# A change to a kernel

A Trainium2 kernel in raw Bass. Each change is traced through the code before it is run; then its result is given, and at the end why.

## The inputs

From the reference program:

~~~python
kernel_name = 'mk_decoder_preln_d1_seqx_r4_30eed7'
~~~

The reference program's inputs, by name, type and shape:

~~~text
x: float32 [8, 256, 256]
ctx_1024: float32 [8, 256, 256]
L0_attn_w1: float32 [256, 256]
L0_attn_w2: float32 [256, 256]
L0_attn_w3: float32 [256, 256]
L0_attn_conv_w: float32 [256, 1, 3]
L0_attn_conv_b: float32 [256]
L0_attn_A_w: float32 [512, 256]
L0_attn_A_b: float32 [512]
L0_attn_B_w: float32 [512, 256]
L0_attn_B_b: float32 [512]
L0_attn_C_w: float32 [256, 512]
L0_attn_C_b: float32 [256]
L0_attn_D_w: float32 [256, 256]
L0_attn_D_b: float32 [256]
L0_attn_dl_w: float32 [512, 256]
L0_attn_dl_b: float32 [512]
L0_xattn_WQ: float32 [256, 256]
L0_xattn_bQ: float32 [256]
L0_xattn_WK: float32 [256, 256]
L0_xattn_bK: float32 [256]
L0_xattn_WV: float32 [256, 256]
L0_xattn_bV: float32 [256]
L0_xattn_WO: float32 [256, 256]
L0_xattn_bO: float32 [256]
L0_ffn_router_w: float32 [8, 256]
L0_ffn_w1: float32 [8, 256, 1024]
L0_ffn_w2: float32 [8, 1024, 256]
~~~

## The kernel

This version passes the check below. Parts that the changes do not touch are left out, as marked.

~~~python
from contextlib import ExitStack
import concourse.bass as bass
from concourse import mybir
F32 = mybir.dt.float32
F32R = mybir.dt.float32r
BF16 = mybir.dt.bfloat16
F16 = mybir.dt.float16
U32 = mybir.dt.uint32
ALU = mybir.AluOpType
ACT = mybir.ActivationFunctionType
AX = mybir.AxisListType
P = 128
B, L, D = 8, 256, 256
N = B * L
DC = D // P
NT = N // P
BLK = 512
TPB = BLK // P
# ... lines 19 to 21 left out
HEADS, HD = 16, 16
SCALE = 1.0 / HD ** 0.5
E, K, FF = 8, 2, 1024
FC = FF // P
CAP = int(1.25 * N * K / E) + 1
ST = 6
SP_ = -(-CAP // (ST * 4)) * 4
# ... lines 29 to 33 left out
NEG = -1e30
VP = 2 * HD
MIX = {}
# ... lines 37 to 53 left out
    def sb(name, shape, dt=F32):
        return ctx.enter_context(nc.sbuf_tensor(f"{prefix}_{name}", shape, dt))
# ... lines 56 to 58 left out
def ge(eng, sem, value):
    if value > 0:
        eng.wait_ge(sem, value)
class Chain:
    def __init__(self, eng, sem):
        self.eng, self.sem, self.n = eng, sem, 0
    def step(self, ins):
        self.n += 1
        ins.then_inc(self.sem, 1)
    def settled(self):
        self.eng.wait_ge(self.sem, self.n)
def split_product(pe, out, parts, first=True, last=True):
    n = 0
    for (lh, ll), (rh, rl) in parts:
        for a, b in ((lh, rh), (lh, rl), (ll, rh)):
            mm = pe.matmul(out, a, b, start=first and n == 0, stop=last and n == 3 * len(parts) - 1)
            n += 1
    return mm
def variance_and_mean(dve, own, ve_sem, st, mom, ve, s):
# ... lines 78 to 80 left out
    own.settled()
    own.step(dve.tensor_scalar(mom[:, 0, s], mom[:, 1, s], 0.5, None, ALU.mult))
    own.step(dve.scalar_tensor_tensor(mom[:, 2, s], mom[:, 2, s], 0.25, mom[:, 2, s], ALU.mult, ALU.mult))
    own.step(dve.tensor_scalar(mom[:, 3, s], mom[:, 3, s], 1.0 / D, EPS, ALU.mult, ALU.add))
    own.settled()
    dve.tensor_tensor(ve[:, s], mom[:, 2, s], mom[:, 3, s], ALU.add).then_inc(ve_sem, 1)
def constants(nc, ctx):
# ... lines 88 to 94 stand in the diff
    pool.memset(c["mhalf"][:, :], -0.5).then_inc(S["zero"], 1)
    pool.memset(c["ident"][:, :], 0.0).then_inc(S["zero"], 1)
    pool.wait_ge(S["zero"], 2)
    pool.affine_select(out=c["ident"][:, :], in_=c["ident"][:, :], compare_op=ALU.not_equal, fill=1.0, base=0,
                       pattern=[[-1, P]], channel_multiplier=1).then_inc(S["ident"], 1)
# ... lines 100 to 117 stand in the diff
HIGH_ORDER = ("w1", "dl_w", "A_w", "B_w", "D_w", "WQ", "w2")
LOW_VECTOR = ("w1", "dl_w", "A_w", "B_w", "D_w")
LOW_GPSIMD = ("WQ", "w2")
PAIRS = ("Q", "T", "D", "W1", "W2", "TC", "W3", "K", "V", "C", "TQ")
def mixer_and_projections(nc, sems, c, x_sb, bo, a, disp, qd, kd, vd):
    with ExitStack() as ctx:
        sb, pb = memory(ctx, nc, "m")
        S = sems["m"]
# ... lines 126 to 150 left out
        vf = sb("vf", [P, TPB, HEADS * VP])
        banks = [pb(f"bank{n}", [P, BLK]) for n in range(8)]
        def weights(name, k, m0, m):
            at, _, out = MIX[name]
            s = slice(at + k * out + m0, at + k * out + m0 + m)
            return wh[:, s], wl[:, s]
        def columns(name):
            at, kc, out = MIX[name]
# ... lines 159 to 172 left out
        def pair(i, name, n):
            return banks[4 + 2 * ((len(PAIRS) * i + PAIRS.index(name)) % 2) + n]
# ... lines 175 to 181 stand in the diff
            @block.sync
            def _(sp):
                def weight(name, sem):
                    at, kc, out = MIX[name]
                    src = a["L0_xattn_" + name] if name in ("WQ", "WK", "WV") else a["L0_attn_" + name]
                    sp.dma_start(stage[:, at:at + kc * out].rearrange("p (k o) -> p k o", k=kc),
                                 src.rearrange("(k p) o -> p k o", p=P)).then_inc(S[sem], 16)
# ... lines 189 to 193 left out
                def load_context(i):
                    ge(sp, S["cT"], DC * i)
                    sp.dma_start(cin[:, :, :], rows(a["ctx_1024"], i)).then_inc(S["c_in"], 16)
                def store(i, dst, sem, done):
                    sp.wait_ge(S[done], DC * (i + 1))
                    for e in range(2):
                        for n, part in enumerate((qkh, qkh, qkl) if dst is qd else (qkh, qkl, qkh)):
                            sp.dma_start(dst.rearrange("(k e s q) n -> e s q k n", k=DC, e=2, s=3)[e, n][:, :, i * BLK:(i + 1) * BLK],
                                         part[64 * e:64 * e + 64, :, :].bitcast(F32)).then_inc(S[sem], 16)
                def store_v(i):
                    sp.wait_ge(S["vf"], 2 * (i + 1))
                    sp.dma_start(vd[i * BLK:(i + 1) * BLK, :].rearrange("(t p) v -> p t v", p=P), vf[:, :, :]).then_inc(S["v_st"], 16)
                load_x(0)
                weight("w1", "in_w1")
                for dst, src in ((cw, a["L0_attn_conv_w"].rearrange("(k p) t -> p k t", p=P)), (cb, a["L0_attn_conv_b"])):
                    sp.dma_start(dst[:], src).then_inc(S["in_conv"], 16)
# ... lines 210 to 212 left out
                for dst, src in ((dlb, a["L0_attn_dl_b"]), (Ab, a["L0_attn_A_b"]), (Bb, a["L0_attn_B_b"]),
                                 (Cb, a["L0_attn_C_b"]), (Db, a["L0_attn_D_b"])):
                    sp.dma_start(dst[:], src).then_inc(S["in_bias"], 16)
# ... lines 216 to 225 left out
                for dst, src in ((bq, a["L0_xattn_bQ"]), (bk, a["L0_xattn_bK"]), (bv[:, 0:D], a["L0_xattn_bV"].to_broadcast([P, D])),
                                 (bv[:, D:2 * D], a["L0_xattn_bV"].to_broadcast([P, D])),
                                 (bo, a["L0_xattn_bO"].to_broadcast([P, D]))):
                    sp.dma_start(dst[:, :], src).then_inc(S["in_rest"], 16)
                for i in range(NBLK + 2):
# ... lines 231 to 237 left out
                    if i == 1:
                        sp.wait_ge(S["blank"], 1)
# ... lines 240 to 242 left out
                sp.wait_ge(S["q_st"], 96 * NBLK)
                sp.wait_ge(S["k_st"], 96 * NBLK)
                sp.wait_ge(S["v_st"], 16 * NBLK)
                sp.wait_ge(S["blanked"], 16 * E)
            @block.gpsimd
            def _(pool):
# ... lines 249 to 260 left out
                def low(name, out, src, high, high_sem, n, count):
                    pool.wait_ge(S[high_sem], count)
                    pool.tensor_tensor(out[:, n, :], src, high[:, n, :].bitcast(F32), ALU.subtract).then_inc(S[name], 1)
# ... lines 264 to 276 left out
                for i in range(NBLK + 2):
# ... lines 278 to 284 left out
                    if i == 0:
                        low_weights(("w2", "w3"))
                        power(3, ve1, rstd1, slice(2 * TPB, NT))
                        split_done(pool, "D_w")
# ... lines 289 to 295 stand in the diff
                    if now:
                        g_low(i, 1)
# ... lines 298 to 307 left out
            def _(act):
                def high_weights(names, sem):
                    first, last = columns(names[0]).start, columns(names[-1]).stop
                    act.wait_ge(S[sem[0]], sem[1])
                    act.activation(wh[:, first:last], stage[:, first:last], ACT.Copy).then_inc(S["wh"], 1)
                def normed(i):
                    act.wait_ge(S["off1"], 1 if i == 1 else 2)
                    ge(act, S["xT"], DC * i)
                    ge(act, S["qT"], DC * (i - 2))
                    for t in range(TPB):
                        n = TPB * i + t
                        act.activation(xn[:, t, :], tile(n), ACT.Identity, bias=off1[:, n:n + 1], scale=rstd1[:, n:n + 1])\
                            .then_inc(S["xn"], 1)
                def x_high(i):
                    for k in range(DC):
                        act.wait_ge(S["xT"], DC * i + k + 1)
                        ge(act, S["v"], 2 * (i - 1))
                        act.activation(xbh[:, k, :], pair(i - 1, "T", k)[:, :], ACT.Copy).then_inc(S["xh"], 1)
                def before_conv(i, m):
# ... lines 327 to 329 left out
                    src = pair(i - 1, "W1", m)[:, :]
                    act.activation(ypad[:, m, :, 1:L + 1], src.rearrange("p (b l) -> p b l", b=2), ACT.Copy)
                    act.activation(cv[:, m, :], src, ACT.Identity, bias=cb[:, m:m + 1], scale=cw[:, m, 1:2]).then_inc(S["tap"], 1)
# ... lines 333 to 336 left out
                def s_high(i, m):
# ... lines 338 to 340 left out
                    act.activation(sh[:, m, :], cv[:, m, :], ACT.Copy).then_inc(S["sh"], 1)
# ... lines 342 to 482 left out
            def _(pe):
                def turn(out, src, sem, each=None):
                    for k in range(DC):
                        for t in range(TPB):
                            if each and k == 0:
                                pe.wait_ge(S[each[0]], each[1] + t + 1)
                            mm = pe.transpose(out[k][:, t * P:(t + 1) * P], src[:, t, k * P:(k + 1) * P], c["ident"][:, :])
# ... lines 490 to 543 left out
                def w3(i):
# ... lines 545 to 548 left out
                    for n in range(2):
                        for j in range(2):
# ... lines 551 to 562 left out
                            mm = pe.matmul(out, *parts[-1], start=False, stop=True, skip_group_check=True)
# ... lines 564 to 571 left out
                def values(i):
                    ge(pe, S["x_out"], 2 * i)
                    pe.wait_ge(S["dx"], DC * (i + 1))
                    for n in range(2):
                        for j in range(2):
                            tok = slice((2 * n + j) * P, (2 * n + j + 1) * P)
                            mm = split_product(pe, pair(i, "V", n)[:, j * D:(j + 1) * D],
# ... lines 579 to 627 left out
            def _(dve):
# ... lines 629 to 685 left out
                    dve.scalar_tensor_tensor(e[:, n % 2, :], ring("A", m)[:, :], Ab[:, m:m + 1], e[:, n % 2, :],
                                             ALU.add, ALU.mult).then_inc(S["ring"], 1)
# ... lines 688 to 708 left out
                def summed(i, m):
# ... lines 710 to 714 left out
                    for b in range(2):
                        s = slice(b * L, (b + 1) * L)
                        src = pair(i, "C", m)[:, s]
# ... lines 718 to 723 left out
                def normed(i):
                    dve.wait_ge(S["rstd"], i + 4)
                    dve.wait_ge(S["xT"], DC * upto(i + 3))
                    for t in range(TPB):
                        n = TPB * i + t
                        dve.tensor_scalar(xn[:, t, :], tile(n), mom2[:, 0, n:n + 1], rstd2[:, n:n + 1],
                                          ALU.subtract, ALU.mult).then_inc(S["xn2"], 1)
# ... lines 731 to 738 left out
                def value(i, n):
# ... lines 740 to 743 left out
                    for s in range(2):
                        ins = dve.tensor_tensor(v_rows(n, s), v_heads(pair(i, "V", n), s), v_heads(bv, s), ALU.add)
# ... lines 746 to 848 left out
def attention_route_experts(nc, sems, c, x_sb, bo, wo_w, router_w, qd, kd, vd, md, disp, w1, w2, out):
    W1 = DC * FF
    W2 = FC * D
    HU = 2 * FC
    TU = 2 * DC
    FG = E * FC
    TOK, E0, DW, WS = D, D + 1, D + 2, D + 3
    GR = 2 * B
    NS = 3 * GR
# ... lines 858 to 864 stand in the diff
        A, S, R, F = sems["a"], sems["w"], sems["r"], sems["f"]
        x3 = sb("x3", [P, NT, XW])
        rw, wo = sb("rw", [P, DC, E]), sb("wo", [P, DC, D])
        st, mom = sb("st", [P, TPB, 6]), sb("mom", [P, 4, TPB])
        ve, rstd, off = sb("ve", [P, TPB]), sb("rstd", [P, TPB]), sb("off", [P, TPB])
        xt = sb("xt", [P, DC, BLK])
        m8, i8 = sb("m8", [P, TPB, 8]), sb("i8", [P, TPB, 8], U32)
        ef, hot = sb("ef", [P, K, TPB]), sb("hot", [P, K, TPB, E])
        both = sb("both", [P, NT, E], BF16)
        tmp, rank = sb("tmp", [P, K, TPB, E]), sb("rank", [P, K, TPB])
# ... lines 875 to 882 left out
        with ExitStack() as early:
            sba, pba = memory(early, nc, "a")
# ... lines 885 to 895 stand in the diff
        rows = [sb(f"rows{n}", [SP_, ST, XW]) for n in range(2)]
        ws, wm, to = sb("ws", [SP_, 2, ST]), sb("wm", [SP_, ST]), sb("to", [SP_, 3, ST], U32)
        xh = [sb(f"xh{n}", [P, DC, SLOTS], F32R) for n in range(2)]
        xl = [sb(f"xl{n}", [P, DC, SLOTS], F32R) for n in range(2)]
        th, v = sb("th", [P, 2, HALF]), sb("v", [P, 4, HALF])
        hh, hl = sb("hh", [P, 3, SLOTS], F32R), sb("hl", [P, 3, SLOTS], F32R)
# ... lines 902 to 908 stand in the diff
            return m[:, :].rearrange("p (k f) -> p k f", k=DC)[:, :, f * P:(f + 1) * P]
        def w2_piece(m, f):
            return m[:, f * D:(f + 1) * D]
        def half(n):
            return slice(n * HALF, (n + 1) * HALF)
        def due(t, offset):
            i, r = divmod(t - offset, 12)
            return i if r == 0 and 0 <= i < NBLK else None
# ... lines 917 to 919 left out
        with nc.Block(no_gpsimd_drain=True) as block:
            @block.sync
            def _(sp):
                def lay(g):
                    b, k = divmod(g, 2)
                    ge(sp, A["st"], 3 * (g - ITEMS + 1))
                    for m, src in ((q3[g % ITEMS], qd), (k3[g % ITEMS], kd)):
                        rows = src.rearrange("(k e s r p) n -> k e (s r) p n", k=DC, e=2, s=3, r=HD)
                        for e in range(2):
# ... lines 929 to 936 stand in the diff
                        sp.dma_start(q3[g % ITEMS][at:at + 2, :, :].bitcast(F32),
                                     md.rearrange("(g n e p) t -> g e n p t", n=2, e=2, p=4)[g, e]).then_inc(A[f"m_in{g % 2}"], 16)
                def values(b):
                    ge(sp, A["pv"], 6 * (b - 1))
                    sp.dma_start(v32[b % 2][:, :, :], vd[b * L:(b + 1) * L, :].rearrange("(t p) v -> p t v", p=P))\
# ... lines 942 to 954 left out
                def store_base(i):
                    sp.wait_ge(S["base"], i + 1)
# ... lines 957 to 959 left out
                sp.wait_ge(A["minus"], 2 * ITEMS)
# ... lines 961 to 963 left out
                sp.dma_start(rw[:, :, :], router_w.rearrange("(k p) e -> p k e", p=P)).then_inc(S["rw"], 16)
                for h in range(2):
                    for j in range(4):
                        at = 2 * HD * j + HD * h
                        src = wo_w.rearrange("(k h j v) d -> h j v k d", k=DC, h=2, j=4)[h, j]
                        sp.dma_start(wo[at:at + HD, :, :], src).then_inc(S["rw"], 16)
# ... lines 970 to 985 left out
                sp.wait_ge(R["sent"], 16 * K * NT)
# ... lines 987 to 992 left out
            def _(pool):
                def with_bias(i):
                    m = x_sb[:, i * TPB * D:(i + 1) * TPB * D].rearrange("p (t d) -> p t d", d=D)
                    pool.tensor_tensor(m, m, bo[:, :].unsqueeze(1).to_broadcast([P, TPB, D]), ALU.add).then_inc(S["xb"], 1)
# ... lines 997 to 999 left out
                def base(i):
                    pool.wait_ge(S["x3"], TPB * (i + 1))
                    m = x_sb[:, i * TPB * D:(i + 1) * TPB * D].rearrange("p (t d) -> p t d", d=D)
                    pool.tensor_tensor(m, m, x3[:, i * TPB:(i + 1) * TPB, 0:D], ALU.add).then_inc(S["base"], 1)
                def scatter(i, n):
                    t, k = divmod(n, K)
                    t += i * TPB
                    if n == 0:
                        pool.wait_ge(S["tok"], 1)
                        pool.wait_ge(R["si"], i + 1)
                        pool.wait_ge(R["wr"], 3 * (i + 1))
                    pool.indirect_dma_start(
                        out=disp, out_offset=bass.IndirectOffsetOnAxis(ap=si[:, k, t:t + 1], axis=0),
                        in_=x3[:, t, :], in_offset=None,
                        bounds_check=E * SLOTS - 1, oob_is_err=False).then_inc(R["sent"], 16)
                def low_w1(e, f):
                    pool.wait_ge(F["w1h"], FC * e + f + 1)
                    pool.tensor_tensor(w1_piece(w1l, f), w1_piece(s1[e % 2], f), w1_piece(w1h, f).bitcast(F32), ALU.subtract)\
                        .then_inc(F["w1l"], 1)
# ... lines 1019 to 1033 left out
                        in_=y[e % 2][:, t, :], in_offset=None, bounds_check=N + SLOTS - 1, oob_is_err=True,
                        compute_op=ALU.add).then_inc(F["added"], 16)
                for m in k3:
# ... lines 1037 to 1046 stand in the diff
                    with_bias(i)
                for t in range(END):
                    if due(t, BOTH) is not None:
# ... lines 1050 to 1057 stand in the diff
                low(0)
                for e in range(E):
                    for f in range(FC):
                        g = FC * e + f
                        if g + 1 < FG:
                            low(g + 1)
                        if e + 1 < E:
# ... lines 1065 to 1067 left out
                for t in range(ST):
                    give(E - 1, t)
                pool.wait_ge(F["added"], 16 * ST * E)
            @block.scalar
            def _(act):
                def exps(n):
# ... lines 1074 to 1086 stand in the diff
                    act.wait_ge(S["xT"], 2 * i + j + 1)
                    ge(act, S["lg"], i)
                    act.activation(xt[:, :, j * L:(j + 1) * L], bank0[:, :].rearrange("p (k t) -> p k t", k=DC), ACT.Copy)\
                        .then_inc(S["xt"], 1)
                def ratio(i):
                    act.wait_ge(R["d"], i + 1)
                    ge(act, R["wr"], 3 * i)
                    act.activation(ex[:, :], d[:, :], ACT.Exp).then_inc(R["ex"], 1)
                def high_w1(e, f):
                    act.wait_ge(F[f"s1_{e % 2}"], 16 * (e // 2 + 1))
                    ge(act, F["h"], HU * (e - 1) + 2 * f + 2)
                    act.activation(w1_piece(w1h, f), w1_piece(s1[e % 2], f), ACT.Copy).then_inc(F["w1h"], 1)
                def turned(e, n):
                    f, k = divmod(n, DC)
                    act.wait_ge(F["T"], TU * e + n + 1)
                    ge(act, F["h"], HU * (e - 1))
                    act.activation(xh[e % 2][:, k, half(f)], tb[n % 2][:, 0:HALF], ACT.Copy).then_inc(F["xh"], 1)
# ... lines 1104 to 1107 left out
                def high(n):
# ... lines 1109 to 1111 left out
                    act.activation(hh[:, g % 3, half(u)], v[:, n % 4, :], ACT.Copy).then_inc(F["hh"], 1)
                def result(e, t):
                    if t < 2:
                        act.wait_ge(F["y"], 2 * e + 1)
                    else:
                        act.wait_ge(F["r"], FC * (e + 1))
                    act.wait_ge(F["ws"], e + 1)
# ... lines 1119 to 1140 stand in the diff
                    silu(n)
                for n in (0, 1):
                    high(n)
                for e in range(E):
                    for f in range(FC):
                        g = FC * e + f
# ... lines 1147 to 1151 left out
                        if e + 1 < E:
                            high_w1(e + 1, f)
                            if f in (3, 4):
                                turned(e + 1, 2 * (f - 3))
                                turned(e + 1, 2 * (f - 3) + 1)
                    for t in (0, 1, 4, 5):
                        result(e, t)
            @block.tensor
# ... lines 1160 to 1175 stand in the diff
                        pe.wait_ge(A[f"laid{g % ITEMS}"], LAID * (g // ITEMS + 1))
                    q, kx = q3[g % ITEMS], k3[g % ITEMS]
                    todo = [(p, e) for p in (range(4) if s == 0 else (2 * s - 2, 2 * s - 1)) for e in range(2)]
                    for n, (p, e) in enumerate(todo):
                        rows, keys = slice(64 * e, 64 * e + 3 * HD), P if s == 0 else L
                        tok = slice(0, P) if s == 0 else slice(P, L)
                        at = e * 4 * P + (p if s == 0 else p % 2) * keys
                        mm = pe.matmul(sbank[:, at:at + keys], q[rows, p, tok], kx[rows, p, 0:keys], start=False,
# ... lines 1184 to 1198 stand in the diff
                        pe.wait_ge(A[f"m_in{g % 2}"], 32 * (g // 2 + 1))
                    q, kx = q3[g % ITEMS], k3[g % ITEMS]
                    for p, e in heads(g, s):
                        rows = slice(64 * e, 64 * e + 3 * HD + 2)
                        tok = slice(P, L) if s == 2 else slice(0, L)
                        key = slice(P, L) if s == 2 else slice(0, P)
                        w = P if s == 2 else L
                        at = e * 4 * P + (p if s == 2 else p % 2) * w
                        mm = pe.matmul(tbank[:, at:at + w], kx[rows, p, key], q[rows, p, tok], start=False, stop=True,
                                       skip_group_check=True)
                    mm.then_inc(A["st"], 1)
                def weigh(n):
                    g, s = divmod(n, 3)
                    b, k = divmod(g, 2)
                    pe.wait_ge(A["exp"], n + 1)
# ... lines 1214 to 1245 stand in the diff
                    pe.wait_ge(A["o"], 2 * b + 2)
                    if b % 2 == 0:
# ... lines 1248 to 1250 left out
                    for t in range(2):
                        for k in range(DC):
                            at = (b % 2) * L + t * P
                            mm = pe.matmul(bank0[:, t * D:(t + 1) * D], ot[:, k, at:at + P], wo[:, k, :],
                                           start=k == 0, stop=k == DC - 1)
                    mm.then_inc(S["y"], 1)
                def x3_turn(i, j):
# ... lines 1258 to 1262 left out
                    for k in range(DC):
                        for t in range(2):
                            mm = pe.transpose(bank0[:, k * L + t * P:k * L + (t + 1) * P],
                                              x3[:, TPB * i + 2 * j + t, k * P:(k + 1) * P], c["ident"][:, :])
# ... lines 1267 to 1273 stand in the diff
                        for k in range(DC):
                            mm = pe.matmul(lb[:, t * E:(t + 1) * E], xt[:, k, t * P:(t + 1) * P], rw[:, k, :],
                                           start=k == 0, stop=k == DC - 1)
# ... lines 1277 to 1283 stand in the diff
                        t0 = max(n + 1 - TPB * i, 0)
                        pe.matmul(own[:, t0:TPB, :], c["onesb"][:, :],
                                  both[:, n, :].unsqueeze(1).to_broadcast([P, TPB - t0, E]),
                                  start=n == 0, stop=False, skip_group_check=True)
                    pe.matmul(own, c["before"][:, :], both[:, TPB * i:TPB * (i + 1), :], start=False, stop=True,
                              skip_group_check=True).then_inc(R["rb"], 1)
                def turn(e, n):
# ... lines 1291 to 1294 left out
                    for t in range(3):
                        mm = pe.transpose(tb[n % 2][:, t * SP_:(t + 1) * SP_], rows[e % 2][:, 3 * f + t, k * P:(k + 1) * P],
                                          c["ident"][0:SP_, 0:SP_])
                    mm.then_inc(F["T"], 1)
# ... lines 1299 to 1311 left out
                def result(g):
# ... lines 1313 to 1316 left out
                    for t in range(ST):
# ... lines 1318 to 1323 left out
                        for a, b in ((hh, w2h), (hh, w2l), (hl, w2h)):
                            mm = pe.matmul(eb[t // 2][0:SP_, (t % 2) * D:(t % 2 + 1) * D], a[:, g % 3, s], w2_piece(b, f),
                                           start=f == 0 and t % 2 == 0 and n == 0, stop=f == FC - 1 and n == 2,
                                           skip_group_check=True)
                            n += 1
                        if f == FC - 1 and t in (1, 3):
                            mm.then_inc(F["y"], 1)
                    mm.then_inc(F["r"], 1)
                for t in range(-LEAD, END):
                    u = t + LEAD
                    if batch_due(t) is not None:
                        project(batch_due(t))
                    for j in range(2):
                        if due(t, TURN + j) is not None:
                            x3_turn(due(t, TURN + j), j)
                    if due(t, LOGITS) is not None:
                        logits(due(t, LOGITS))
                    if due(t, RANKS) is not None:
                        ranks(due(t, RANKS))
                    if 0 <= t < NS:
                        turned_mask(t)
                    if u < NS:
                        mask(u)
                    if 0 <= t < NS:
# ... lines 1348 to 1355 stand in the diff
                    turn(0, n)
                hidden(0)
                for e in range(E):
                    for f in range(FC):
                        g = FC * e + f
# ... lines 1361 to 1367 left out
            def _(dve):
                own = Chain(dve, R["step"])
                step, settled = own.step, own.settled
                def maxima(u):
# ... lines 1372 to 1394 stand in the diff
                    dve.wait_ge(S["y"], b + 1)
                    m = x_sb[:, 2 * b * D:(2 * b + 2) * D]
# ... lines 1397 to 1403 left out
                def offset(i):
                    dve.wait_ge(S["rstd"], i + 1)
                    dve.scalar_tensor_tensor(off[:, :], mom[:, 0, :], -1.0, rstd[:, :], ALU.mult, ALU.mult).then_inc(S["off"], 1)
                def choose(i):
# ... lines 1408 to 1412 left out
                    for t in range(TPB):
                        dve.max_index(i8[:, t, :], m8[:, t, :], lb[:, t * E:(t + 1) * E]).then_inc(R["i8"], 1)
                    ge(dve, R["ex"], i)
                    dve.tensor_tensor(d[:, :], m8[:, :, 1], m8[:, :, 0], ALU.subtract).then_inc(R["d"], 1)
                    dve.wait_ge(R["i8"], TPB * (i + 1))
# ... lines 1418 to 1423 left out
                    dve.tensor_tensor(both[:, mine, :], hot[:, 0, :, :], hot[:, 1, :, :], ALU.add).then_inc(R["both"], 1)
                    dve.tensor_copy(x3[:, mine, E0], ef[:, 0, :]).then_inc(R["wr"], 1)
                    dve.wait_ge(R["ex"], i + 1)
# ... lines 1427 to 1430 left out
                    dve.tensor_tensor(x3[:, mine, WS], ex[:, :], wr[:, :], ALU.mult).then_inc(R["wr"], 1)
                    dve.wait_ge(R["wr"], 3 * i + 2)
                    dve.tensor_tensor(x3[:, mine, DW], wr[:, :], x3[:, mine, WS], ALU.subtract).then_inc(R["wr"], 1)
                def place(i):
                    mine = slice(TPB * i, TPB * (i + 1))
                    dve.wait_ge(R["rb"], i + 1)
                    counts = rb.rearrange("p (t e) -> p t e", t=TPB)
                    dve.tensor_tensor(tmp[:, :, :, :], counts.unsqueeze(1).to_broadcast([P, K, TPB, E]), hot[:, :, :, :],
                                      ALU.mult).then_inc(R["tmp"], 1)
                    dve.wait_ge(R["tmp"], i + 1)
                    step(dve.tensor_reduce(rank[:, :, :], tmp[:, :, :, :], AX.X, ALU.add))
                    settled()
                    step(dve.tensor_scalar(far[:, :, :], rank[:, :, :], float(CAP), float(FAR), ALU.is_ge, ALU.mult))
                    step(dve.scalar_tensor_tensor(at_[:, :, :], ef[:, :, :], float(SLOTS), rank[:, :, :], ALU.mult, ALU.add))
                    settled()
                    dve.tensor_tensor(si[:, :, mine], at_[:, :, :], far[:, :, :], ALU.add).then_inc(R["si"], 1)
                def split_w2(e, f):
                    dve.wait_ge(F[f"s2_{e % 2}"], 16 * (e // 2 + 1))
                    ge(dve, F["r"], FC * (e - 1) + f + 1)
                    step(dve.tensor_copy(w2_piece(w2h, f), w2_piece(s2[e % 2], f)))
                    settled()
                    dve.tensor_tensor(w2_piece(w2l, f), w2_piece(s2[e % 2], f), w2_piece(w2h, f).bitcast(F32), ALU.subtract)\
                        .then_inc(F["w2l"], 1)
# ... lines 1454 to 1462 left out
                def turned(e, n):
                    f, k = divmod(n, DC)
                    dve.wait_ge(F["xh"], TU * e + n + 1)
                    dve.tensor_tensor(xl[e % 2][:, k, half(f)], tb[n % 2][:, 0:HALF], xh[e % 2][:, k, half(f)].bitcast(F32),
                                      ALU.subtract).then_inc(F["xl"], 1)
                def gate(n):
# ... lines 1469 to 1472 left out
                    dve.scalar_tensor_tensor(v[:, n % 4, :], th[:, n % 2, :], 1.0, hb[n % 3][:, 0:HALF],
                                             ALU.add, ALU.mult).then_inc(F["v"], 1)
# ... lines 1475 to 1479 left out
                def result(e, t):
                    dve.wait_ge(F["y"], 2 * e + 2)
                    ge(dve, F["added"], 16 * ST * (e - 1))
                    dve.tensor_scalar(y[e % 2][:, t, :], eb[1][0:SP_, (t % 2) * D:(t % 2 + 1) * D], ws[:, e % 2, t:t + 1], None, ALU.mult)\
                        .then_inc(F["y_dve"], 1)
                for t in range(-LEAD, END):
# ... lines 1486 to 1493 stand in the diff
                        x2(batch_due(t))
                    if due(t, NORM) is not None:
# ... lines 1496 to 1505 stand in the diff
                gate(0)
                gate(1)
                low(0)
                for e in range(E):
                    for f in range(FC):
                        g = FC * e + f
# ... lines 1512 to 1526 left out
def build(nc, a, out):
    with ExitStack() as ctx:
        sems = {phase: Sems(ctx, nc, phase) for phase in "mawrf"}
        sb, _ = memory(ctx, nc, "g")
# ... lines 1531 to 1534 left out
        md = nc.dram_tensor("md", (2 * B * K * 8, L), F32).ap()
# ... lines 1536 to 1539 left out
        attention_route_experts(nc, sems, c, x_sb, bo, a["L0_xattn_WO"], a["L0_ffn_router_w"], qd, kd, vd, md, disp,
# ... lines 1541 to 1577 left out
~~~

## The check

Each version is built for the chip and then run in the instruction-level simulator with its race detector on. The run must end, and the outputs must be finite and agree with the reference within bounds. A version can fail by a data race, a semaphore race, a deadlock, NaN or inf, wrong values, a read of memory that it has not written, or a refusal by the build. The simulator fills memory that was never written with NaN and refuses most reads of bytes that still belong to an earlier tile.

## Change 1, to the kernel above

~~~diff
--- before.py
+++ after.py
@@ -88,7 +88,7 @@
     sb, _ = memory(ctx, nc, "c")
     return {
         "ident": sb("ident", [P, P]), "identb": sb("identb", [P, P], BF16), "identr": sb("identr", [P, P], F32R),
-        "mask": sb("mask", [P, P], BF16), "before": sb("before", [P, P], BF16), "onesb": sb("onesb", [P, P], BF16),
+        "later": sb("later", [P, 2, 2, P], BF16), "laterT": sb("laterT", [P, 2, 2, P], BF16), "before": sb("before", [P, P], BF16), "onesb": sb("onesb", [P, P], BF16),
         "blank": sb("blank", [SP_, ST, XW]), "mhalf": sb("mhalf", [P, NT]), "iota": sb("iota", [P, E]),
     }
 def first_constants(pool, S, c):
@@ -100,18 +100,22 @@
 def other_constants(pool, S, c):
     pool.memset(c["blank"][:, :, :], 0.0).then_inc(S["zero"], 1)
     pool.memset(c["identb"][:, :], 0.0).then_inc(S["zero"], 1)
-    pool.memset(c["mask"][:, :], 0.0).then_inc(S["zero"], 1)
+    pool.memset(c["later"][:, :, :, :], 0.0).then_inc(S["zero"], 1)
+    pool.memset(c["laterT"][:, :, :, :], 0.0).then_inc(S["zero"], 1)
     pool.memset(c["onesb"][:, :], 1.0).then_inc(S["zero"], 1)
     pool.memset(c["before"][:, :], 1.0).then_inc(S["zero"], 1)
     for e in range(E):
         pool.memset(c["iota"][:, e:e + 1], float(e)).then_inc(S["zero"], 1)
-    pool.wait_ge(S["zero"], 7 + E)
+    pool.wait_ge(S["zero"], 8 + E)
     pool.iota(c["blank"][:, :, D:D + 1].bitcast(U32), [[1, ST], [1, 1]], base=N, channel_multiplier=ST)\
         .then_inc(S["blank"], 1)
     pool.affine_select(out=c["identb"][:, :], in_=c["identb"][:, :], compare_op=ALU.not_equal, fill=1.0, base=0,
                        pattern=[[-1, P]], channel_multiplier=1).then_inc(S["constant"], 1)
-    pool.affine_select(out=c["mask"][:, :], in_=c["mask"][:, :], compare_op=ALU.is_ge, fill=NEG,
-                       base=0, pattern=[[-1, P]], channel_multiplier=1).then_inc(S["constant"], 1)
+    for e in range(2):
+        pool.affine_select(out=c["later"][:, e, :, :], in_=c["later"][:, e, :, :], compare_op=ALU.is_ge, fill=NEG,
+                           base=P // 2 * e, pattern=[[-P // 2, 2], [1, P]], channel_multiplier=-1).then_inc(S["constant"], 1)
+        pool.affine_select(out=c["laterT"][:, e, :, :], in_=c["laterT"][:, e, :, :], compare_op=ALU.is_ge, fill=NEG,
+                           base=-P // 2 * e, pattern=[[P // 2, 2], [-1, P]], channel_multiplier=1).then_inc(S["constant"], 1)
     pool.affine_select(out=c["before"][:, :], in_=c["before"][:, :], compare_op=ALU.is_ge,
                        fill=0.0, base=-1, pattern=[[1, P]], channel_multiplier=-1).then_inc(S["constant"], 1)
 RING = {"dl": (0, 2, 5, 8), "A": (1, 3, 6, 9), "B": (4, 7, 10, 11)}
@@ -175,7 +179,7 @@
         def upto(i):
             return min(i, NBLK)
         def v_rows(n, s):
-            return vf[:, 2 * n:2 * n + 2, :].rearrange("p t (k j q v) -> p (t k) j q v", k=DC, j=4, q=4)[:, :, :, 3 * s, :]
+            return vf[:, 2 * n:2 * n + 2, :].rearrange("p t (k j q v) -> p (t k) j q v", k=DC, j=4, q=4)[:, :, :, 2 * s, :]
         def v_heads(m, s):
             return m[:, :].rearrange("p (k s j v) -> p k s j v", s=2, j=4, v=HD)[:, :, s, :, :]
         with nc.Block() as block:
@@ -289,7 +293,7 @@
                     if now:
                         g_low(i, 0)
                     if i == 0:
-                        pool.memset(vf[:, :, :], 0.0).then_inc(S["vzero"], 1)
+                        pool.memset(vf[:, :, :], 1.0).then_inc(S["vzero"], 1)
                     if last and now:
                         z_low(i - 1, 0)
                         z_low(i - 1, 1)
@@ -858,7 +862,7 @@
     LEAD = 7
     ITEMS = 4
     LAID = 16 * 4
-    PROJECT, BOTH, NORM, TURN, LOGITS, RANKS, SEND = 8, 14, 16, 17, 21, 24, 25
+    PROJECT, BOTH, NORM, TURN, LOGITS, RANKS, SEND = 8, 14, 16, 19, 22, 24, 26
     END = 12 * (NBLK - 1) + SEND + TPB * K
     with ExitStack() as ctx:
         sb, pb = memory(ctx, nc, "w")
@@ -885,11 +889,12 @@
             q3 = [sba(f"q3_{n}", [P, 4, L], F32R) for n in range(ITEMS)]
             k3 = [sba(f"k3_{n}", [P, 4, L], F32R) for n in range(ITEMS)]
             v32 = [sba(f"v32_{n}", [P, 2, HEADS * VP]) for n in range(2)]
-            ones = sba("ones", [P, 2, VP])
-            nm = [sba(f"nm{n}", [P, 2, 2, 4]) for n in range(2)]
-            mt = [sba(f"mt{n}", [8, 2, L], F32R) for n in range(2)]
+            nm = [sba(f"nm{n}", [P, 2, 4, 2]) for n in range(2)]
+            mx = sba("mx", [P, 2, 2 * 8], F32R)
+            mt = [sba(f"mt{n}", [P, 32]) for n in range(2)]
             pr = [sba(f"pr{n}", [P, 8 * P]) for n in range(3)]
-            rc, ot = sba("rc", [P, L]), sba("ot", [P, DC, BLK])
+            po, rc = sba("po", [P, 2, DC * 4, VP]), sba("rc", [P, 2, DC * 4])
+            on, ot = sba("on", [P, L]), sba("ot", [P, DC, BLK])
             sbank, tbank = pba("scores", [P, 8 * P]), pba("turned", [P, 8 * P])
             obank = [pba(f"out{n}", [P, 4 * P]) for n in range(2)]
             bank0, bank1 = pba("shared0", [P, 4 * P]), pba("shared1", [P, 4 * P])
@@ -902,7 +907,7 @@
         y = [sb(f"y{n}", [SP_, ST, D]) for n in range(2)]
         b0, b1, b2, b3, b4, b5, b6, b7 = [pb(f"bank{n}", [P, 512]) for n in range(8)]
         tb, hb, eb = (b0, b1), (b2, b3, b7), (b4, b5, b6)
-        mt_bank, lb, rb = bank1[0:8, 0:L], bank1[:, L:L + TPB * E], bank1[:, L + TPB * E:L + 2 * TPB * E]
+        lb, rb = bank1[:, L:L + TPB * E], bank1[:, L + TPB * E:L + 2 * TPB * E]
         def tile(m, n):
             return m[:, n * D:(n + 1) * D]
         def w1_piece(m, f):
@@ -929,8 +934,8 @@
                             sp.dma_start(m[64 * e:64 * e + 3 * HD, :, :].bitcast(F32), rows[k, e][:, :, b * L:(b + 1) * L])\
                                 .then_inc(A[f"laid{g % ITEMS}"], 16)
                 def maxima(g):
-                    sp.wait_ge(A["ml"], g + 1)
-                    sp.dma_start(md.rearrange("(g n h) t -> g h n t", n=2, h=8)[g], mt[g % 2][:, :, :].bitcast(F32)).then_inc(A["md"], 16)
+                    sp.wait_ge(A["mx"], g + 1)
+                    sp.dma_start(md.rearrange("(g c) (t j q) -> g j (c t) q", c=16, t=2, q=32)[g], mt[g % 2][:, :]).then_inc(A["md"], 16)
                     sp.wait_ge(A["md"], 16 * (g + 1))
                     for e in range(2):
                         at = 64 * e + 3 * HD
@@ -1037,10 +1042,6 @@
                     for e in range(2):
                         pool.memset(m[64 * e + 32:64 * e + 64, :, :].bitcast(F32), -1.0).then_inc(A["minus"], 1)
                 pool.wait_ge(A["minus"], 2 * ITEMS)
-                pool.memset(ones[:, :, :], 0.0).then_inc(A["ones"], 1)
-                pool.wait_ge(A["ones"], 1)
-                for n in range(2):
-                    pool.memset(ones[:, n, n * HD:(n + 1) * HD], 1.0).then_inc(A["ones"], 1)
                 pool.iota(x3[:, :, TOK:TOK + 1].bitcast(U32), [[P, NT], [1, 1]], base=0, channel_multiplier=1)\
                     .then_inc(S["tok"], 1)
                 for i in range(NBLK):
@@ -1050,8 +1051,8 @@
                         power(due(t, BOTH))
                     if due(t, TURN) is not None:
                         base(due(t, TURN))
-                    if t % 4 == 2 and t // 4 < FC:
-                        low_w1(0, t // 4)
+                    if t % 6 == 3 and t // 6 < FC:
+                        low_w1(0, t // 6)
                     for n in range(TPB * K):
                         if due(t, SEND + n) is not None:
                             scatter(due(t, SEND + n), n)
@@ -1074,13 +1075,9 @@
                     act.wait_ge(A["st"], n + 1)
                     ge(act, A["pv"], n - 2)
                     act.activation(pr[n % 3][:, :], tbank[:, :], ACT.Exp, scale=SCALE).then_inc(A["exp"], 1)
-                def maxima_high(g):
-                    act.wait_ge(A["mT"], g + 1)
-                    ge(act, A["md"], 16 * (g - 1))
-                    act.activation(mt[g % 2][:, 0, :], mt_bank, ACT.Copy).then_inc(A["mh"], 1)
-                def normed(i):
+                def normed(i, j):
                     act.wait_ge(S["off"], i + 1)
-                    for t in range(TPB):
+                    for t in (2 * j, 2 * j + 1):
                         act.activation(x3[:, TPB * i + t, 0:D], tile(x_sb, TPB * i + t), ACT.Identity,
                                        bias=off[:, t:t + 1], scale=rstd[:, t:t + 1]).then_inc(S["x3"], 1)
                 def x3_copy(i, j):
@@ -1119,22 +1116,19 @@
                     ge(act, F["added"], 16 * ST * (e - 1))
                     act.activation(y[e % 2][:, t, :], eb[t // 2][0:SP_, (t % 2) * D:(t % 2 + 1) * D], ACT.Copy,
                                    scale=ws[:, e % 2, t:t + 1]).then_inc(F["y_act"], 1)
-                maxima_high(0)
-                maxima_high(1)
                 for t in range(END):
                     if t < NS:
                         exps(t)
-                    if t % 3 == 2 and (t + 4) // 3 < GR:
-                        maxima_high((t + 4) // 3)
-                    if due(t, NORM) is not None:
-                        normed(due(t, NORM))
+                    for j in range(2):
+                        if due(t, NORM + 1 + j) is not None:
+                            normed(due(t, NORM + 1 + j), j)
                     for j in range(2):
                         if due(t, TURN + j) is not None:
                             x3_copy(due(t, TURN + j), j)
                     if due(t, LOGITS) is not None:
                         ratio(due(t, LOGITS))
-                    if t % 4 == 2 and t // 4 < FC:
-                        high_w1(0, t // 4)
+                    if t % 6 == 3 and t // 6 < FC:
+                        high_w1(0, t // 6)
                 for n in range(TU):
                     turned(0, n)
                 for n in (0, 1):
@@ -1160,16 +1154,20 @@
             def _(pe):
                 def heads(g, s):
                     return [(p, e) for p in range(4) for e in range(2) if s == 2 or p // 2 == s]
+                def corners(bank, start, m, later):
+                    for r in range(2):
+                        for e in range(2):
+                            tile_rows = slice(64 * e, 64 * e + 64)
+                            out = bank[:, e * 4 * P:(e + 1) * 4 * P].rearrange("q (p k) -> q p k", p=m)
+                            pe.matmul(out[:, :, start + 64 * r:start + 64 * r + 64], later[tile_rows, e, r, :],
+                                      c["identb"][tile_rows, tile_rows].unsqueeze(1).to_broadcast([64, m, 64]),
+                                      start=r == 0, stop=False, skip_group_check=True)
                 def mask(u):
-                    s = u % 3
                     ge(pe, A["nm"], u)
-                    for e in range(2):
-                        bank = sbank[:, e * 4 * P:(e + 1) * 4 * P]
-                        out = bank.rearrange("q (p k) -> q p k", p=4) if s == 0 else \
-                            bank.rearrange("q (p k) -> q p k", p=2)[:, :, P:2 * P]
-                        n = 4 if s == 0 else 2
-                        pe.matmul(out, c["identb"][:, :], c["mask"][:, :].unsqueeze(1).to_broadcast([P, n, P]),
-                                  start=True, stop=False, skip_group_check=True)
+                    if u % 3 == 0:
+                        corners(sbank, 0, 4, c["later"])
+                    else:
+                        corners(sbank, P, 2, c["later"])
                 def scores(u):
                     g, s = divmod(u, 3)
                     if s == 0:
@@ -1184,15 +1182,8 @@
                                        stop=True, skip_group_check=True)
                     mm.then_inc(A["s"], 1)
                 def turned_mask(n):
-                    s = n % 3
                     ge(pe, A["exp"], n)
-                    for e in range(2):
-                        bank = tbank[:, e * 4 * P:(e + 1) * 4 * P]
-                        out = bank.rearrange("k (p q) -> k p q", p=4) if s == 2 else \
-                            bank.rearrange("k (p q) -> k p q", p=2)[:, :, 0:P]
-                        m = 4 if s == 2 else 2
-                        pe.matmul(out, c["mask"][:, :], c["identb"][:, :].unsqueeze(1).to_broadcast([P, m, P]),
-                                  start=True, stop=False, skip_group_check=True)
+                    corners(tbank, 0, 4 if n % 3 == 2 else 2, c["laterT"])
                 def turned(n):
                     g, s = divmod(n, 3)
                     if s == 0:
@@ -1214,32 +1205,17 @@
                     if s == 0:
                         ge(pe, A["o"], g - 1)
                         pe.wait_ge(A[f"v_in{b % 2}"], 16 * (b // 2 + 1))
-                        if g == 0:
-                            pe.wait_ge(A["ones"], 3)
                     t, w = (1, P) if s == 2 else (0, L)
                     for h in ((0, 1) if s == 2 else (s,)):
-                        for part in range(2):
-                            for j in range(4):
-                                jj, e = divmod(j, 2)
-                                p = 2 * h + jj
-                                at = e * 4 * P + (p if s == 2 else p % 2) * w
-                                head = 8 * k + 2 * j + h
-                                lhs = ones[:, h, :] if part else v32[b % 2][:, t, head * VP:(head + 1) * VP]
-                                mm = pe.matmul(obank[g % 2][32 * j:32 * j + 32, part * L + L - w:part * L + L], lhs,
-                                               pr[n % 3][:, at:at + w], start=s == 0 and part == 0, stop=True,
-                                               skip_group_check=True)
+                        for j in range(4):
+                            jj, e = divmod(j, 2)
+                            p = 2 * h + jj
+                            at = e * 4 * P + (p if s == 2 else p % 2) * w
+                            head = 8 * k + 2 * j + h
+                            mm = pe.matmul(obank[g % 2][32 * j:32 * j + 32, (h + 1) * L - w:(h + 1) * L],
+                                           v32[b % 2][:, t, head * VP:(head + 1) * VP], pr[n % 3][:, at:at + w],
+                                           start=s == 0, stop=True, skip_group_check=True)
                     mm.then_inc(A["pv"], 1)
-                def turn_maxima(g):
-                    pe.wait_ge(A["nm"], 3 * g + 3)
-                    ge(pe, A["ml"], g)
-                    i = (3 * g - 4 - LOGITS) // 12
-                    ge(pe, R["i8"], TPB * (i + 1))
-                    i = (3 * g - 4 - RANKS) // 12
-                    ge(pe, R["tmp"], i + 1)
-                    for q in range(2):
-                        mm = pe.matmul(mt_bank[:, q * P:(q + 1) * P], nm[g % 2][:, q, :, :].rearrange("p e h -> p (e h)"),
-                                       c["ident"][:, :], start=True, stop=True)
-                    mm.then_inc(A["mT"], 1)
                 def project(b):
                     if b == 0:
                         pe.wait_ge(S["rw"], 16 * 9)
@@ -1267,7 +1243,6 @@
                     mm.then_inc(S["xT"], 1)
                 def logits(i):
                     pe.wait_ge(S["xt"], 2 * (i + 1))
-                    pe.wait_ge(A["ml"], min(4 * i + 9, GR))
                     ge(pe, R["i8"], TPB * i)
                     ge(pe, R["tmp"], i)
                     for t in range(TPB):
@@ -1277,7 +1252,6 @@
                     mm.then_inc(S["lg"], 1)
                 def ranks(i):
                     pe.wait_ge(R["both"], i + 1)
-                    pe.wait_ge(A["ml"], min(4 * i + 10, GR))
                     ge(pe, R["tmp"], i)
                     own = rb.rearrange("p (t e) -> p t e", t=TPB)
                     for n in range(TPB * (i + 1) - 1):
@@ -1348,8 +1322,6 @@
                         turned(t)
                     if u < NS:
                         scores(u)
-                    if t % 3 == 2 and 0 <= (t + 4) // 3 < GR:
-                        turn_maxima((t + 4) // 3)
                     if 1 <= t <= NS:
                         weigh(t - 1)
                 for n in range(TU):
@@ -1372,23 +1344,32 @@
                     g, s = divmod(u, 3)
                     dve.wait_ge(A["s"], u + 1)
                     if s == 0:
-                        ge(dve, A["mT"], g - 1)
-                        src, dst = sbank[:, :].rearrange("q (h k) -> q h k", h=8), nm[g % 2][:, 0, :, :].rearrange("q e h -> q (e h)")
+                        src, dst = sbank[:, :].rearrange("q (e p k) -> q e p k", e=2, p=4), nm[g % 2][:, :, :, 0]
                     else:
-                        src = sbank[:, :].rearrange("q (e p k) -> q e p k", e=2, p=2)
-                        dst = nm[g % 2][:, 1, :, 2 * s - 2:2 * s]
+                        src, dst = sbank[:, :].rearrange("q (e p k) -> q e p k", e=2, p=2), nm[g % 2][:, :, 2 * s - 2:2 * s, 1]
                     dve.tensor_reduce(dst, src, AX.X, ALU.max).then_inc(A["nm"], 1)
-                def maxima_low(g):
-                    dve.wait_ge(A["mh"], g + 1)
-                    dve.tensor_tensor(mt[g % 2][:, 1, :], mt_bank, mt[g % 2][:, 0, :].bitcast(F32), ALU.subtract).then_inc(A["ml"], 1)
+                def turn_maxima(g):
+                    dve.wait_ge(A["nm"], 3 * g + 3)
+                    ge(dve, A["mx"], g)
+                    flat = nm[g % 2][:, :, :, :].rearrange("q e p t -> q (e p t)")
+                    step(dve.tensor_copy(mx[:, 0, :], flat))
+                    settled()
+                    step(dve.tensor_tensor(mx[:, 1, :], flat, mx[:, 0, :].bitcast(F32), ALU.subtract))
+                    settled()
+                    ge(dve, A["md"], 16 * (g - 1))
+                    dve.transpose(mt[g % 2][:, :], mx[:, :, :].rearrange("q n c -> q (n c)").bitcast(F32)).then_inc(A["mx"], 1)
                 def divide(g):
                     b, k = divmod(g, 2)
                     dve.wait_ge(A["pv"], 3 * g + 3)
-                    step(dve.reciprocal(rc[:, :], obank[g % 2][:, L:2 * L]))
+                    step(dve.transpose(po[:, :, :, :].rearrange("p h j r -> p (h j r)"), obank[g % 2][:, :]))
+                    settled()
+                    step(dve.reciprocal(rc[:, :, :], po[:, :, :, HD]))
+                    settled()
+                    step(dve.tensor_tensor(on[:, :].rearrange("p (j h v) -> p h j v", h=2, v=HD), po[:, :, :, 0:HD],
+                                           rc[:, :, :].unsqueeze(3).to_broadcast([P, 2, 2 * 4, HD]), ALU.mult))
                     settled()
                     ge(dve, S["y"], b - 1)
-                    dve.tensor_tensor(ot[:, k, (b % 2) * L:(b % 2 + 1) * L], obank[g % 2][:, 0:L], rc[:, :], ALU.mult)\
-                        .then_inc(A["o"], 1)
+                    dve.transpose(ot[:, k, (b % 2) * L:(b % 2 + 1) * L], on[:, :]).then_inc(A["o"], 1)
                 def x2(b):
                     i, j = divmod(b, 2)
                     dve.wait_ge(S["xb"], i + 1)
@@ -1486,8 +1467,8 @@
                     u = t + LEAD
                     if u < NS:
                         maxima(u)
-                    if t % 3 == 2 and 0 <= (t + 4) // 3 < GR:
-                        maxima_low((t + 4) // 3)
+                    if u < NS and u % 3 == 2:
+                        turn_maxima(u // 3)
                     if t % 3 == 0 and 1 <= t // 3 <= GR:
                         divide(t // 3 - 1)
                     if batch_due(t) is not None:
@@ -1496,10 +1477,10 @@
                         offset(due(t, NORM))
                     if due(t, LOGITS) is not None:
                         choose(due(t, LOGITS))
-                    if due(t, RANKS) is not None:
-                        place(due(t, RANKS))
-                    if t >= 0 and t % 4 == 1 and t // 4 < FC:
-                        split_w2(0, t // 4)
+                    if due(t, RANKS + 1) is not None:
+                        place(due(t, RANKS + 1))
+                    if t % 6 == 5 and 0 <= t // 6 < FC:
+                        split_w2(0, t // 6)
                 slot_weights(0)
                 for n in range(TU):
                     turned(0, n)
~~~

### Trace

1. The hunks, in order.
 - Constants: `mask` is replaced by bf16 `later` and `laterT`, [128,2,2,128]. `S["zero"]` target becomes 8+E, and `S["constant"]` gets 6 increments where it had 3.
 - `v_rows` takes slot `2 * s`. The `vf` memset becomes 1.0.
 - Schedule constants: TURN 17→19, LOGITS 21→22, SEND 25→26.
 - SBUF: `ones` goes, `nm` is reshaped, `mx`, `po` and `on` are new, `mt` becomes [128,32] and `rc` becomes [128,2,8]. `mt_bank` goes.
 - SP `maxima`: waits `A["mx"]` and stores `mt` to `md` through a new pattern.
 - Pool: the `ones` memsets go, and `low_w1` runs every 6 ticks.
 - ACT: `maxima_high` goes, and `normed(i, j)` runs at NORM+1+j.
 - PE: `corners`, one V product in `weigh`, no `turn_maxima`, and no `A["ml"]` waits.
 - DVE: `turn_maxima` and `divide` by transposes, `place` at RANKS+1, `split_w2` every 6 ticks.

2. Constants. First memsets 2, then blank, identb, later, laterT, onesb, before and 8 iota columns: 2+6+8=16=8+E. Does `later` give the causal mask? The product gives out[q, 64r+kk] = later[64e+kk, e, r, q]. The select value there is 64e−64r+q−(64e+kk) = q−(64r+kk), so keys after q get NEG. `laterT` gives query−key in the same way. No printed line waits on `S["constant"]`. The printed uses are in the second block, after the first `nc.Block()`, so no fault is shown.

3. `corners` in PSUM. `sbank` and `tbank` are two banks each, with e choosing the bank. Row tile e (rows 64e to 64e+63) writes only bank e, and the 48- or 50-row products of `scores` and `turned` keep the same assignment. Two row tiles therefore never share a bank. r=0 has `start` and clears the bank's bits. r=1 writes other columns whose bits are clear, so it overwrites. For m=2, start=P, r=1, the columns are 192 to 255 of each 256. The columns with no mask also have clear bits and are overwritten by the scores. The Trainium skill's PSUM page states both effects.

4. V and `weigh`. Each (k,j) has 64 columns in q slots 0 to 3. Slots 0 and 2 take values, 1 and 3 stay 1.0, so head h has 16 values and 16 ones. `weigh` s=0 writes columns 0:256 with start in each quadrant j. s=1 writes 256:512 onto clear bits. s=2 adds into 128:256 and 384:512. `obank` is one full bank, and each quadrant gets one start per g. Correct.

5. `divide`. The 32×32 transpose puts obank[32j+r, h·256+32c+t] at po[32j+t, h, c, r]. r=16 is a denominator, which fills `rc` [128,2,8]. `on` column is 32c+16h+v. The second transpose gives ot[32j+16h+v, 32c+t], the row order of `wo` (`at = 2 * HD * j + HD * h`). Each dependent step has `settled()`. `obank` is free before `A["o"]` rises, which closes `ge(pe, A["o"], g - 1)`.

6. Maxima. `nm` flattens to c=8e+2p+t. `mx` column is 16n+c, so mt[32j+16n+c, q] holds token 128t+32j+q. In `md` the group (c t) has strides 256 and 128, which merge, and its row order is n,e,p as the load reads it. The store is [4,32,32] against [128,32]: equal counts and equal order. Whether the builder accepts the different shapes cannot be settled from the lines. `mx` reuse waits `A["mx"]` ≥ g; `mt` reuse waits `A["md"]` ≥ 16(g−1), the store of g−2. DVE reaches that wait at t=3g−5, after PE needed the same store at t=3g−6, so no new cycle arises.

7. Removed `ml` waits. They kept `logits` and `ranks` apart from `mt_bank` in bank1. No DVE, ACT or PE line touches `mt_bank` any more, so they go with it. `choose` and `place` still signal `i8` and `tmp`.

8. New schedule on PE, which shares `bank0` between `project` (read by `x2`) and `x3_turn` (read by `x3_copy`). The definition of `batch_due` is left out. `project(2)` waits `A["o"]` ≥ 6, thus divide(5), which DVE reaches at t=18. divide(5) needs `weigh(17)`, which PE issues at the end of t=18. PROJECT=8 and a 12-tick period for two batches put batch 2 at t=8+12=20. Batch 1 at 14 agrees with BOTH=14.
 Before the change, `x3_turn(0,0)` and `(0,1)` stood at t=17 and 18, both before `project(2)`. Now they stand at 19 and 20. In the loop `project(batch_due(t))` is printed before `x3_turn(due(t, TURN + j), j)`, so at t=20 PE issues project(2), then x3_turn(0,1).

9. Which wait does project(2) carry? `if b % 2 == 0:` opens it, and lines 1248 to 1250 are left out and untouched. In the passing version `bank0` was last filled by x3_turn(0,1) and read by ACT's `x3_copy(0,1)`. Could that order have come from elsewhere? `A["o"]` ≥ 6 follows from pv 18 and exp 18. ACT issues exps(17) at t=17, before x3_copy(0,1) at t=18, so nothing there covers the copy. The `S["y"]` count does not cover it either. The copy's signal is `S["xt"]`, so the even-batch wait has to ask for xt ≥ 2, directly or through something later than it.

10. Running it now: at t=19 PE does x3_turn(0,0), and ACT copies it, xt=1. At t=20 PE stops in project(2) for xt ≥ 2. The second increment comes from x3_copy(0,1), which has `act.wait_ge(S["xT"], 2 * i + j + 1)` = 2. That comes from x3_turn(0,1), behind project(2) in PE's own stream. PE waits on ACT and ACT on PE. The same repeats for i=1 (project(4) at 32) and i=2 (project(6) at 44).

11. Could an alternative reading escape? If the hidden wait asked only for xt=1, the passing version would have raced on `bank0` between project(2) and the copy at t=18. The race detector passed it, so that reading is unlikely.

12. Remaining places. `high_w1` and `low_w1` at t=3,9,…,45 and `split_w2` at 5,…,47 give eight pieces each, all inside END=70. `normed` (17, 18) precedes the turns (19, 20). `place` at 25 precedes scatter at 26.

13. Weighing: the arithmetic of the masks, V layout and transposes holds. The moved TURN slot puts the second half turn behind an even `project` that has to wait for its copy. That cycle is met at t=20 on every schedule. The store's shape is a smaller doubt. The forecast is a deadlock, with the uncertainty resting on the left-out `bank0` wait.

Verdict before the run: it deadlocks (chance of passing: 22 in 100).

### Result

The version deadlocked.

~~~text
DeadlockException: Deadlock detected!
simulate(): machine quiescent with 24 timeline(s) still parked — deadlock:
  Core 0: ACT waits for PE, PE waits for ACT.
  Core 0: ACT is stuck at I-3575 (EventSemaphore, just before kernel.py:1077): a_st (Sem183) is 20 and must be >= 21. PE I-5530 (Matmult, kernel.py:1198) would add 1, but comes 24 instructions after I-5503, where PE is stuck; 27 more instructions would add to it.
  Core 0: PE is stuck at I-5503 (Matmult, kernel.py:1230): w_xt (Sem227) is 1 and must be >= 2. ACT I-3578 (Activation, kernel.py:1086) would add 1, but comes 2 instructions after I-3575, where ACT is stuck; 6 more instructions would add to it.
  Core 0: DVE is stuck at I-9080 (TensorReduce, kernel.py:1350): a_s (Sem236) is 27 and must b
~~~

## Trying a fix

Steps 8 to 10 found it. PE holds at line 1230, `project(2)`'s product, with `w_xt` 1 of 2; `x3_copy(0, 1)` (1086) would add one, but `exps(20)` (1077) holds ACT at `a_st` 20 of 21. `TURN` = 19 is the slip; the DVE sentence is cut.

~~~diff
--- before.py
+++ after.py
@@ -863,5 +863,5 @@
     ITEMS = 4
     LAID = 16 * 4
-    PROJECT, BOTH, NORM, TURN, LOGITS, RANKS, SEND = 8, 14, 16, 19, 22, 24, 26
+    PROJECT, BOTH, NORM, TURN, LOGITS, RANKS, SEND = 8, 14, 16, 18, 22, 24, 26
     END = 12 * (NBLK - 1) + SEND + TPB * K
     with ExitStack() as ctx:
@@ -1121,6 +1121,6 @@
                         exps(t)
                     for j in range(2):
-                        if due(t, NORM + 1 + j) is not None:
-                            normed(due(t, NORM + 1 + j), j)
+                        if due(t, NORM + j) is not None:
+                            normed(due(t, NORM + j), j)
                     for j in range(2):
                         if due(t, TURN + j) is not None:
~~~

The half turns fall at 18 and 19, so the second copy follows `exps(19)` and needs nothing behind `project(2)`. The halves of `normed` move to 16 and 17, so all of `x3` is ready whether the left-out wait of `x3_turn` asks for half or whole. At 16 `offset` needs only PE work up to that tick. Later blocks repeat every 12 ticks. The risk is a fault after tick 20 that the deadlock hid. Chance of passing: 77 in 100.

The patched version passed the check.

The run confirms that the deadlock is gone and that none follows after t=20; the patched version was not run on a chip. Two turns at t=18 and 19 cure the cycle. `TURN` gives up one of the two ticks that the change had added. `NORM + j` brings both `normed` halves one tick nearer to `offset`; it guards against a guess at the left-out wait of `x3_turn`, and no run shows that it is needed.

## Why change 1 failed

The rule is a wait whose increment sits behind it in a ring of in-order streams. It comes from the code and the message. The Trainium skill's hang page lists unsatisfiable waits as a cause, and its PSUM page gives ACT a strict FIFO and PE matmuls in program order, so a chip would hang too.

With TURN at 17, the second half turn and its copy were at t=18, two trips before `project(2)`.

The trace in hindsight. The forecast was right. Steps 8 to 10 decided it: the turn moved to 19 and 20, `project(2)` at t=20, and its wait for xt 2. Step 10 names a real edge, "That comes from x3_turn(0,1), behind project(2)", but omits the one ACT meets first: `exps(20)` precedes `x3_copy(0,1)` and waits for `turned(20)`, also behind `project(2)`. Step 8 inferred the left-out `batch_due`, and steps 9 and 11 the hidden wait; the message bears both out for t=20. The repeats at 32 and 44 are never reached. Step 6's doubt over the store's shape is settled: this version built, and the patched version passed with the store as it was.

To carry over. When a schedule constant moves a stage that shares a PSUM bank or another buffer with a second stage, list per engine what is issued in that trip. Check that the instruction releasing the buffer, and everything ahead of it on its engine, needs nothing placed behind the waiting instruction, directly or through another engine.
